# A change to a kernel

A Trainium2 kernel in raw Bass. Each change is traced through the code before it is run; then its result is given, and at the end why.

## The inputs

From the reference program:

~~~python
kernel_name = 'mk_seq_postln_d1_jaxref_r4_c45933'
_drawn_inputs = setup_inputs
def setup_inputs(seed: int=0):
    np.random.seed(seed)
    _w = jnp.asarray
    def _L0_attn_setup():
        import jax, jax.numpy as jnp
        import numpy as np
        K_FACTOR = 0.5
        key = jax.random.key(seed)
        k1, k2, k3, k4 = jax.random.split(key, 4)
        B, S, H, I = (1, 512, 1024, 2752)
        x = jax.random.normal(k1, (B, S, H), dtype=jnp.float32)
        w_gate = jax.random.normal(k2, (I, H), dtype=jnp.float32) * 0.02
        w_up = jax.random.normal(k3, (I, H), dtype=jnp.float32) * 0.02
        w_down = jax.random.normal(k4, (H, I), dtype=jnp.float32) * 0.02
        return {'x': x, 'w_gate': w_gate, 'w_up': w_up, 'w_down': w_down}
    _L0_attn_in = _L0_attn_setup()
    def _L0_ffn_setup():
        import jax, jax.numpy as jnp
        import numpy as np
        LORA_SCALING = 1.0 / 2.0
        def _qlora_linear(x, wq, A, B):
            w = jnp.tile(wq, (1, 4))
            base = x @ w.T
            lora = x @ A.T @ B.T
            return base + lora * LORA_SCALING
        key = jax.random.key(seed)
        ks = jax.random.split(key, 10)
        d, h, r = (1024, 2752, 2)
        return {'x': jax.random.normal(ks[0], (16, 1, d), dtype=jnp.float32), 'w1q': jax.random.normal(ks[1], (h, d // 4), dtype=jnp.float32) * 0.02, 'a1': jax.random.normal(ks[2], (r, d), dtype=jnp.float32) * 0.02, 'b1': jax.random.normal(ks[3], (h, r), dtype=jnp.float32) * 0.02, 'w3q': jax.random.normal(ks[4], (h, d // 4), dtype=jnp.float32) * 0.02, 'a3': jax.random.normal(ks[5], (r, d), dtype=jnp.float32) * 0.02, 'b3': jax.random.normal(ks[6], (h, r), dtype=jnp.float32) * 0.02, 'w2q': jax.random.normal(ks[7], (d, h // 4), dtype=jnp.float32) * 0.02, 'a2': jax.random.normal(ks[8], (r, h), dtype=jnp.float32) * 0.02, 'b2': jax.random.normal(ks[9], (d, r), dtype=jnp.float32) * 0.02}
    _L0_ffn_in = _L0_ffn_setup()
    _d = {'L0_attn_x': _L0_attn_in['x'], 'L0_attn_w_gate': _L0_attn_in['w_gate'], 'L0_attn_w_up': _L0_attn_in['w_up'], 'L0_attn_w_down': _L0_attn_in['w_down'], 'L0_ffn_w1q': _L0_ffn_in['w1q'], 'L0_ffn_a1': _L0_ffn_in['a1'], 'L0_ffn_b1': _L0_ffn_in['b1'], 'L0_ffn_w3q': _L0_ffn_in['w3q'], 'L0_ffn_a3': _L0_ffn_in['a3'], 'L0_ffn_b3': _L0_ffn_in['b3'], 'L0_ffn_w2q': _L0_ffn_in['w2q'], 'L0_ffn_a2': _L0_ffn_in['a2'], 'L0_ffn_b2': _L0_ffn_in['b2']}
    _x0 = _d['L0_attn_x']
    _d['L0_attn_x'] = jax.random.normal(jax.random.fold_in(jax.random.key(seed), 1), (2, 1024, 1024), dtype=_x0.dtype)
    del _x0
    return _d
def setup_inputs(seed=0):
    import zlib
    import numpy as np
    out = dict(_drawn_inputs(seed))
    spreads = {}
    factors = {'L0_ffn_a1': 8.0,
     'L0_ffn_b1': 8.0,
     'L0_ffn_a3': 8.0,
     'L0_ffn_b3': 8.0,
     'L0_ffn_a2': 8.0,
     'L0_ffn_b2': 8.0}
    for name, (base, spread) in spreads.items():
        noise = np.random.default_rng([zlib.crc32(name.encode()), seed]).standard_normal(out[name].shape)
        drawn = base * np.exp(spread * noise) if base else spread * noise
        out[name] = jnp.asarray(drawn.astype(out[name].dtype))
    for name, factor in factors.items():
        out[name] = (out[name] * factor).astype(out[name].dtype)
    return out
~~~

## The kernel

This version passes the check below. Parts that the changes do not touch are left out, as marked.

~~~python
from contextlib import ExitStack
import concourse.bass as bass
from concourse import mybir
F32 = mybir.dt.float32
F32R = mybir.dt.float32r
I8 = mybir.dt.int8
I32 = mybir.dt.int32
ALU = mybir.AluOpType
ACT = mybir.ActivationFunctionType
AX = mybir.AxisListType
P = 128
TOK, H, I = 2048, 1024, 2752
TB = 512
NB = TOK // TB
NT = TB // P
KH = H // P
CW = 512
WIDTHS = (CW, CW, CW, CW, 384, 320)
NJ = len(WIDTHS)
FIRST = [sum(WIDTHS[:j]) for j in range(NJ)]
assert sum(WIDTHS) == I
EW = 344
KEEP_FROM = I // 2
NC = -(-I // P)
TAIL = I - (NC - 1) * P
SQ = 32
GROUPS = P // SQ
RING = 5
SETS = [list(range(FIRST[j] // P, -(-(FIRST[j] + WIDTHS[j]) // P))) for j in range(NJ)]
ROUNDS = 6
BIG = 1.0e30
EPS = 1e-5
NG = NJ * KH
ND = 2 * NC
Y_ROWS = NT * H // TB
YC = NC - Y_ROWS
J_Y = next(j for j in range(NJ) if SETS[j][-1] >= YC)
J_ORDER = list(range(J_Y, NJ)) + list(range(J_Y - 1, -1, -1))
D_ORDER = [c for j in J_ORDER for c in SETS[j][::-1]]
Y_USED = 2 * (NC - SETS[J_Y][0])
assert TAIL == P // 2 and sorted(D_ORDER) == list(range(NC))
J_LAST = [J_Y - 1] + [j for j in J_ORDER if j != J_Y - 1]
D_LAST = [c for j in J_LAST for c in SETS[j][::-1]]
Y_USED_LAST = Y_USED + 2 * len(SETS[J_Y - 1])
XF_BANKS = ((4, 6, 5), (2, 3, 7), (5, 6, 7))
FOLDED = [(0, 0), (0, 1), (1, 0), (1, 1), (0, 2), (1, 2), (2, 0), (2, 1), (2, 2)]
Q4 = 4
HQ = H // Q4
KQ = HQ // P
IQ = I // Q4
CQ = -(-IQ // P)
LASTQ = IQ - (CQ - 1) * P
PAIR = 2 * LASTQ
R = 2
LORA = 0.5
STEPS = (CQ - 1) * Q4 + Q4 // 2
IB = (CQ - 1) * Q4 * P + Q4 // 2 * PAIR
T2 = PAIR
LR = T2 + R
assert T2 % 32 == 0 and LR <= P
NW2 = 2 * CQ
UP = 32
QUAD = (0, UP, 2 * UP, 3 * UP)
LX = QUAD[-1] + 3 * R
PAIRS = STEPS // 2
FOLDS = 2 * CQ
SENT_0 = (16, 20, 24, 32, 36, 43)
CAST_0 = (21, 25, 29, 37, 41, 47)
A_AT, A_LAST = (8, 11, 12, 13), (6, 8, 10, 12)
TOKENS_AT, TOKENS_LAST = (14, 15, 21, 24), (13, 14, 21, 25)
STORE_AT, STORE_LAST = (19, 22, 30, 31), (19, 23, 28, 32)
def sent_at(b, n):
    first = SENT_0 if b == 0 else [KH * (j + 2) - 1 for j in range(NJ)]
    at = [(j, n - f) for j, f in enumerate(first)]
    twos = {2: (0, 1), 3: (2, 3)}
    ones = {2: (0,), 3: (1,), 4: (2,), 5: (3,)}
    return [(j, k, (twos if b == 0 or j == NJ - 1 else ones).get(k, ())) for j, k in at if 0 <= k < GROUPS + 2]
def cast_at(b, n):
    first = CAST_0 if b == 0 else [KH * (j + 2) + (6 if j < NJ - 1 else 4) for j in range(NJ)]
    return [(j, n - f) for j, f in enumerate(first) if f <= n < f + NT]
def width(j):
    return WIDTHS[j]
def d_order(b):
    return D_ORDER if b < NB - 1 else D_LAST
def gate_at(b):
    return 0 if b == 0 else 2 * NG + (2 * NG + ND) * (b - 1)
def up_at(b):
    return NG if b == 0 else gate_at(b) + NG + ND
def down_at(b):
    return gate_at(b + 1) + (NG if b < NB - 1 else 0)
LAST_D = down_at(NB - 1)
USED2 = LAST_D + ND
def rows_of(c):
    return P if c < CQ - 1 else PAIR
def rows2_of(c):
    return P if c < CQ - 1 else LR
def steps_of(c):
    return Q4 if c < CQ - 1 else Q4 // 2
def number(h, p, bb):
    return 2 * PAIRS * h + 2 * p + bb
def ends(p):
    return p % 2 == 1 or p == PAIRS - 1
def place(m):
    c = m // Q4
    return c, m - Q4 * c, rows_of(c)
class Steps:
    def __init__(self, eng, sem):
        self.eng, self.sem, self.base, self.n, self.outer = eng, sem, 0, 0, []
    def mark(self, ins):
        ins.then_inc(self.sem, 1)
        self.n += 1
        return self
    def done(self):
        self.eng.wait_ge(self.sem, self.base + self.n)
    def done_apart(self, passed):
        self.done()
        self.eng.sem_inc(passed, 1)
    def loop(self, i, per):
        self.outer.append((self.base, self.n))
        self.base, self.n = self.base + self.n + i * per, 0
    def end(self, per, count):
        assert self.n == per, (self.n, per)
        base, n = self.outer.pop()
        self.base, self.n = base, n + per * count
def program(nc, xT, xtok, wg, wu, wd, w13, w2, a13, arow, a2, b1, b3, out):
    x1 = nc.dram_tensor("x1", (NB, P, NT, H), F32, kind="Internal").ap()
    folded = nc.dram_tensor("folded", (3, P, NT * HQ), F32, kind="Internal").ap()
    turning = nc.dram_tensor("turning", (NB, NJ, P, NT * CW), F32, kind="Internal").ap()
    with ExitStack() as ctx:
        def sem(name):
            return ctx.enter_context(nc.semaphore(name))
        room = 212600
        arena = ctx.enter_context(nc.sbuf_tensor("arena", [P, room], I8))
        start = nc.sbuf_base - room if nc.sbuf_base >= room else 0
        at = {"next": start}
        def sb(name, shape, dt, size, offset=None):
            n = size
            for d in shape[1:]:
                n *= d
            o = at["next"] if offset is None else offset
            if offset is None:
                at["next"] = -(-(o + n) // 32) * 32
                assert at["next"] <= start + room, (name, at["next"] - start)
            at[name] = o
            return nc.alloc_sbuf_tensor_at(name, shape, dt, offset=o)
        v = sb("v", [P, NT, I], F32, 4)
        hTh = sb("hTh", [P, NC * TB], F32R, 4)
        hTl = sb("hTl", [P, NC * TB], F32R, 4)
        squares = sb("squares", [P, NC * TB], F32, 4, offset=at["hTh"])
        landed = sb("landed", [P, NC * TB], F32, 4, offset=at["hTl"])
        s0 = sb("s0", [P, NT * I], F32, 4, offset=at["hTh"])
        w0 = sb("w0", [P, NT * I], F32, 4, offset=at["hTl"])
        xTh = sb("xTh", [P, KH, TB], F32R, 4)
        xTl = sb("xTl", [P, KH, TB], F32R, 4)
        wh = sb("wh", [P, RING * CW], F32R, 4)
        wl = sb("wl", [P, RING * CW], F32R, 4)
        x_in_place = sb("x_in_place", [P, KH, TB], F32, 4, offset=at["xTl"])
        w_in_place = sb("w_in_place", [P, RING * CW], F32, 4, offset=at["wl"])
        sgn = sb("sgn", [P, NT, I], I8, 1)
        junkd = sb("junkd", [P, I], I8, 1)
        junka = sb("junka", [P, I // 2], I8, 1)
        ident = sb("ident", [P, P], F32, 4)
        y = sb("y", [P, NT, H], F32, 4, offset=at["hTh"] + YC * TB * 4)
        scr = sb("scr", [P, I // 2], F32, 4)
        mags = sb("mags", [P, NT, NJ], F32, 4)
        tc = sb("tc", [P, 2, NT], F32, 4)
        lc = sb("lc", [P, 2, NT], F32, 4)
        hc = sb("hc", [P, 2, NT], F32, 4)
        le = sb("le", [P, 2, NT], F32, 4)
        qa = sb("qa", [P, 2, NT], F32, 4)
        qb = sb("qb", [P, 2, NT], F32, 4)
        negt = sb("negt", [P, NT], F32, 4)
        ssum = sb("ssum", [P, 2, 2], F32, 4)
        sadd = sb("sadd", [P, 2], F32, 4)
        cand = sb("cand", [P, 16], F32, 4)
        top8 = sb("top8", [P, 8], F32, 4)
        pick = sb("pick", [P, 8], F32, 4)
        iota8 = sb("iota8", [P, 8], F32, 4)
        flag = sb("flag", [P, 1], F32, 4)
        bit = sb("bit", [P, NT], I32, 4)
        taken = sb("taken", [P, NT], I32, 4)
        carry = sb("carry", [P, 1], F32, 4)
        stats = sb("stats", [P, NT, 2, 6], F32, 4)
        mv = sb("mv", [P, NT, 2], F32, 4)
        ve = sb("ve", [P, NT], F32, 4)
        mhalf = sb("mhalf", [P, NT], F32, 4)
        rstd = sb("rstd", [P, NT], F32, 4)
        nbias = sb("nbias", [P, NT], F32, 4)
        dots = sb("dots", [P, NB - 1, NT, 2, R], F32, 4)
        xt = (sb("xt0", [P, H], F32, 4, offset=at["scr"]), sb("xt1", [P, H], F32, 4, offset=at["junkd"]))
        assert at["junkd"] + 4 * H <= at["ident"]
        junkx = sb("junkx", [P, H], I8, 1, offset=at["scr"] + 4 * H)
        assert at["scr"] + 5 * H <= at["mags"]
        over = {"at": at["v"]}
        def put(name, shape, dt):
            n = 4
            for d in shape[1:]:
                n *= d
            o = over["at"]
            over["at"] = -(-(o + n) // 32) * 32
            return sb(name, shape, dt, 4, offset=o)
        w2h = put("w2h", [P, CQ, H], F32R)
        b13 = put("b13", [P, IB], F32R)
        a13s = put("a13s", [P, KH, LX], F32)
        a2raw = put("a2raw", [P, STEPS, R], F32)
        split_b = put("split_b", [P, 2], F32)
        split_x = put("split_x", [P, 2], F32)
        rep = put("rep", [P, 2, NT, P], F32)
        assert over["at"] <= at["hTh"]
        over["at"] = at["xTh"]
        w2l = put("w2l", [P, CQ, H], F32R)
        w2_in_place = sb("w2_in_place", [P, CQ, H], F32, 4, offset=at["w2l"])
        xa = put("xa", [P, 2, H], F32)
        assert over["at"] <= at["wh"]
        over["at"] = at["hTh"]
        xsh = put("xsh", [P, 2, KQ, TB], F32R)
        xsl = put("xsl", [P, 2, KQ, TB], F32R)
        lx = put("lx", [P, 2, TB], F32R)
        acc = put("acc", [P, 2, R, TB], F32)
        assert over["at"] <= at["y"]
        over["at"] = at["hTl"]
        hq0h = put("hq0h", [P, CQ, TB], F32R)
        hq0l = put("hq0l", [P, CQ, TB], F32R)
        hq1h = put("hq1h", [P, CQ, TB], F32R)
        w13l = put("w13l", [P, 2, 2, 512], F32R)
        assert over["at"] <= at["xTh"]
        over["at"] = at["wh"]
        hq1l = put("hq1l", [P, CQ, TB], F32R)
        w13h = put("w13h", [P, 2, 2, 512], F32R)
        assert over["at"] <= at["sgn"]
        hqh, hql = (hq0h, hq1h), (hq0l, hq1l)
        fold = (sb("fold0", [P, CQ, TB], F32, 4, offset=at["hq0l"]), sb("fold1", [P, CQ, TB], F32, 4, offset=at["hq1l"]))
        w13_in_place = sb("w13_in_place", [P, 2, 2, 512], F32, 4, offset=at["w13l"])
        ya = (sb("ya0", [P, 2, H], F32, 4, offset=at["w13l"]), sb("ya1", [P, 2, H], F32, 4, offset=at["w13h"]))
        over["at"] = at["sgn"]
        x1T = put("x1T", [P, 2, KH, P], F32)
        xf = put("xf", [P, KQ, P], F32)
        rep2 = put("rep2", [P, NT, P], F32)
        assert over["at"] <= at["ident"]
        over["at"] = at["sgn"]
        sg = put("sg", [P, 2, TB], F32)
        h2 = put("h2", [P, 2, TB], F32)
        over["at"] = at["sgn"]
        braw = put("braw", [P, IB], F32)
        assert over["at"] <= at["ident"]
        over["at"] = at["scr"]
        rest = put("rest", [P, TB], F32)
        sel = put("sel", [P, R, LR], F32)
        assert over["at"] <= at["mags"]
        halves = sb("halves", [P, KH // 2, P], F32, 4, offset=at["rest"])
        def down_done(name, h):
            c = (at[name] - at[h]) // (TB * 4)
            assert c <= YC
            return LAST_D + 2 * (NC - c)
        def y_tile(b, t):
            return ya[t // 2][:, t % 2, :] if b % 2 == 0 else y[:, t, :]
        psum = ctx.enter_context(nc.psum_tensor("banks", [P, 8, 512], F32))
        banks = [psum[:, i, :] for i in range(8)]
        raw_in = [sem(f"raw_in{i}") for i in range(RING)]
        w13_in = [[sem(f"w13_in{i}{w}") for w in range(2)] for i in range(2)]
        x_raw = [sem(f"x_raw{i}") for i in range(KH)]
        x_hi, x_lo = sem("x_hi"), sem("x_lo")
        w2_raw = [sem(f"w2_raw{i}") for i in range(NW2)]
        w2_hi, w2_lo = sem("w2_hi"), sem("w2_lo")
        hi_done, lo_done, pe_used = sem("hi_done"), sem("lo_done"), sem("pe_used")
        g_done, g_freed = sem("g_done"), sem("g_freed")
        u0_copied, w0_ready = sem("u0_copied"), sem("w0_ready")
        u_done, u_freed = sem("u_done"), sem("u_freed")
        squares_done, t_hi, t_lo = sem("squares_done"), sem("t_hi"), sem("t_lo")
        t_out = sem("t_out")
        t_in = [sem(f"t_in{i}") for i in range(2)]
# ... lines 272 to 285 left out
        a_in, tok_done, xf_out, xf_in = sem("a_in"), sem("tok_done"), sem("xf_out"), sem("xf_in")
# ... lines 287 to 297 left out
        FRONT, BACK = slice(0, NT - 1), slice(NT - 1, NT)
        def ring(n, cols=CW):
            return slice(n % RING * CW, n % RING * CW + cols)
        J_A = next(j for j in range(NJ) if FIRST[j] + width(j) > I - H)
        def in_chunk(j, t):
            o = NT * FIRST[j] + t * width(j)
            return slice(o, o + width(j))
        def cols(j):
            return slice(FIRST[j], FIRST[j] + width(j))
        def h_part(h, j, g):
            n = len(SETS[j]) * P
            o = SETS[j][0] * TB + g * n
            return h[:, o:o + n]
        def h_tile(h, c, g):
            j = next(j for j in range(NJ) if c in SETS[j])
            m = c - SETS[j][0]
            return h_part(h, j, g)[:, m * P:(m + 1) * P]
        @block.sync
        def _(sp):
            def load(n, src, cols):
                if n >= RING:
                    sp.wait_ge(pe_used, n - RING + 1)
                sp.sem_inc(passed_sp, 1)
                sp.dma_start(w_in_place[:, ring(n, cols)], src).then_inc(raw_in[n % RING], 16)
            def load_gu(w, base, i):
                load(base + i, w[i, :, 0:width(i // KH)], width(i // KH))
            def load_x(b, k):
                if b:
                    sp.wait_ge(pe_used, gate_at(b) - KH + k + 1)
                sp.sem_inc(passed_sp, 1)
                sp.dma_start(x_in_place[:, k, :], xT[b, :, k * TB:(k + 1) * TB]).then_inc(x_raw[k], 16)
# ... lines 329 to 343 left out
            def load_a_row(b, c):
                sp.wait_ge(squares_done, NT * NJ * b)
                sp.sem_inc(passed_sp, 1)
                sp.dma_start(v[:, c, I - H:I], arow[:, c, :]).then_inc(a_in, 16)
            def load_tokens(b, t):
                n = NT * b + t
                sp.wait_ge(x1_out, 16 * NT * (b + 1))
                if n >= 2:
                    sp.sem_inc(passed_sp, 1)
                    sp.wait_ge(xf_out, 16 * (n - 1))
                sp.sem_inc(passed_sp, 1)
                sp.dma_start(xt[n % 2][:, :], x1[b, :, t, :]).then_inc(xt_in[n % 2], 16)
            def store_folded(b, t):
                n = NT * b + t
                sp.wait_ge(tok_done, n + 1)
                sp.sem_inc(passed_sp, 1)
                sp.dma_start(folded[b, :, t * HQ:(t + 1) * HQ], xt[n % 2][:, 0:HQ]).then_inc(xf_out, 16)
            def tokens_at(b, i, a_at, store_at, load_at):
                if i in a_at:
                    load_a_row(b, a_at.index(i))
                if i in store_at:
                    store_folded(b - 2, store_at.index(i))
                if i in load_at:
                    load_tokens(b - 2, load_at.index(i))
            def load_gate(b):
                for i in range(NG):
                    load_gu(wg, gate_at(b), i)
                    if b >= 2:
                        tokens_at(b, i, A_AT, STORE_AT, TOKENS_AT)
                    if b == 1:
                        send_squares(0, i)
# ... lines 375 to 381 left out
            def load_up(b):
                for i in range(NG):
                    load_gu(wu, up_at(b), i)
                    if b:
                        send_squares(b, i)
                    if b < NB - 1 and i >= NG - 3:
                        load_x(b + 1, i - (NG - 3))
            def load_d(b, d):
                c, n = d_order(b)[d // 2], d % 2
                load(down_at(b) + d, wd[c * P:(c + 1) * P, n * 512:(n + 1) * 512], CW)
            def x_tiles(b):
                sp.wait_ge(pe_used, down_at(b) + (Y_USED if b < NB - 1 else Y_USED_LAST))
                sp.sem_inc(passed_sp, 1)
                sp.dma_start(y[:, :, :], xtok[b, :, :, :]).then_inc(x_in, 16)
# ... lines 396 to 404 left out
            def load_w2(d):
                rows = rows2_of(d // 2)
                sp.dma_start(w2_in_place[0:rows, d // 2, (d % 2) * 512:(d % 2 + 1) * 512],
                             w2[d // 2, 0:rows, (d % 2) * 512:(d % 2 + 1) * 512]).then_inc(w2_raw[d], 16)
            def load_small():
                sp.wait_ge(t_hi, NT * NJ * NB)
                sp.dma_start(a13s[:, :, :], a13).then_inc(small_in, 16)
                sp.dma_start(a2raw[:, :, :], a2).then_inc(small_in, 16)
            def load_b(g, half):
                sp.wait_ge(b_zero, 1)
                for i, src in ((0, b1), (1, b3)):
                    r0 = UP * (2 * half + i) + R * g
                    sp.dma_start(braw[r0:r0 + R, :], src).then_inc(b_in, 16)
            def load_xa(b, t):
                sp.wait_ge(x1_out, 16 * NT * (b + 1))
                sp.sem_inc(passed_sp, 1)
                if t < 2:
                    sp.wait_ge(xf_turned, (6, 9)[t])
                else:
                    sp.wait_ge(x1t_done, t - 1)
                sp.sem_inc(passed_sp, 1)
                sp.dma_start(xa[:, (t + 1) % 2, :], x1[b, :, t, :]).then_inc(xa_in[t % 2], 16)
            def load_xf(b):
                sp.wait_ge(xf_out, 16 * NT * (b + 1))
                sp.sem_inc(passed_sp, 1)
                if b == 2:
                    sp.wait_ge(xf_turned, 2)
                    sp.sem_inc(passed_sp, 1)
                sp.dma_start(xa[:, b % 2, :], folded[b, :, :]).then_inc(xf_in, 16)
            def load_13(h, p):
                n = PAIRS * h + p
                if n >= 2:
                    sp.wait_ge(w13_used, n - 1)
                else:
                    sp.wait_ge(pe_used, LAST_D + Y_USED_LAST)
                if h and p < 2:
                    sp.sem_inc(passed_sp, 1)
                    sp.wait_ge(out_done, 16 * NT * (2 * h - 1))
                for w in range(2):
                    sp.sem_inc(passed_sp, 1)
                    sp.dma_start(w13_in_place[:, n % 2, w, :], w13[p, w, :, :]).then_inc(w13_in[n % 2][w], 16)
# ... lines 446 to 458 left out
            for d in range(ND):
                load_d(NB - 1, d)
                send_squares(NB - 1, NG + d)
                tokens_at(NB, d, A_LAST, STORE_LAST, TOKENS_LAST)
                if d == 5:
                    sp.wait_ge(pe_used, LAST_D)
# ... lines 465 to 502 left out
            def less(hi, lo, landed, done):
                nc.gpsimd.tensor_tensor(lo, landed, hi.bitcast(F32), ALU.subtract).then_inc(done, 1)
            def low(n, hi, lo, landed):
                pool.wait_ge(hi_done, n + 1)
                less(hi, lo, landed, lo_done)
            def low_gu(base, i):
                s = ring(base + i, width(i // KH))
                low(base + i, wh[:, s], wl[:, s], w_in_place[:, s])
            def low_x(b, k):
                pool.wait_ge(x_hi, KH * b + k + 1)
                less(xTh[:, k, :], xTl[:, k, :], x_in_place[:, k, :], x_lo)
            def low_d(b, d):
                n = down_at(b) + d
                s = ring(n)
                if d_order(b)[d // 2] < NC - 1:
                    low(n, wh[:, s], wl[:, s], w_in_place[:, s])
                else:
                    pool.wait_ge(lo_done, n)
                    low(n, wh[TAIL:P, s], wh[TAIL:P, s], w_in_place[TAIL:P, s])
                    pool.wait_ge(lo_done, n + 1)
            def gate_times_up(j, t):
                w = w0[:, in_chunk(j, t)]
                pool.wait_ge(u0_copied, 4 * j + t + 1)
                nc.gpsimd.tensor_tensor(w, w, s0[:, in_chunk(j, t)], ALU.mult).then_inc(w0_ready, 1)
            def low_gate(b):
                for i in range(NG):
                    if b and i < KH:
                        low_x(b, i)
                    low_gu(gate_at(b), i)
                    if b == 1 and KH <= i < KH + NT:
                        gate_times_up(NJ - 1, i - KH)
            def inv_std(n, whole=slice(0, NT)):
                pool.wait_ge(ve_ready, n + 1)
                nc.gpsimd.tensor_tensor(rstd[:, whole], ve[:, whole], mhalf[:, whole], ALU.pow).then_inc(rstd_ready, 1)
# ... lines 537 to 557 left out
            def low_13(h, p):
                n = PAIRS * h + p
                for w in range(2):
                    pool.wait_ge(w13_hi, 2 * n + w + 1)
                    less(w13h[:, n % 2, w, :], w13l[:, n % 2, w, :], w13_in_place[:, n % 2, w, :], w13_lo)
            def low_q(h, c, bb):
                rows = rows_of(c)
                pool.wait_ge(qh_done, FOLDS * h + 2 * c + bb + 1)
                nc.gpsimd.tensor_tensor(hql[bb][0:rows, c, :], fold[bb][0:rows, c, :], hqh[bb][0:rows, c, :].bitcast(F32),
                                        ALU.subtract).then_inc(ql_done, 1)
            def pairs(h):
                for p in range(PAIRS):
                    if p < PAIRS - 1:
                        low_13(h, p + 1)
                    if p and ends(p - 1):
                        low_q(h, (p - 1) // 2, 1)
                    if ends(p):
                        low_q(h, p // 2, 0)
                low_q(h, CQ - 1, 1)
# ... lines 577 to 589 left out
            def high(landed, count, hi, piece):
                act.wait_ge(landed, count)
                nc.scalar.copy(hi, piece).then_inc(hi_done, 1)
            def high_ring(n, cols):
                high(raw_in[n % RING], 16 * (n // RING + 1), wh[:, ring(n, cols)], w_in_place[:, ring(n, cols)])
            def high_gu(base, i):
                high_ring(base + i, width(i // KH))
            def high_d(b, d):
                high_ring(down_at(b) + d, CW)
            def high_x(b, k):
                act.wait_ge(x_raw[k], 16 * b + 16)
                nc.scalar.copy(xTh[:, k, :], x_in_place[:, k, :]).then_inc(x_hi, 1)
            def evac(b, j):
                if b >= 2 and j == J_A:
                    act.wait_ge(tok_done, NT * (b - 1))
                for t in range(NT):
                    if t < NT - 1:
                        act.wait_ge(g_done, 3 * NJ * b + 3 * j + t + 1)
                    else:
                        act.wait_ge(pe_used, gate_at(b) + KH * (j + 1))
                    if b == 1:
                        act.wait_ge(u_freed, 8 + 4 * j + t + 1)
                    dst = s0[:, in_chunk(j, t)] if b == 0 else v[:, t, cols(j)]
                    nc.scalar.activation(dst, banks[2 * t + j % 2][:, 0:width(j)], ACT.Silu).then_inc(g_freed, 1)
            def gate(b):
                for j in range(NJ):
                    for i in range(KH):
                        if j == 0:
                            high_x(b, i)
                        high_gu(gate_at(b), KH * j + i)
                        if i == 2 and j:
                            evac(b, j - 1)
                        if b >= 2:
                            turned(b - 1, NG + KH * j + i)
# ... lines 624 to 638 left out
            def turned(b, n):
                for j, g in cast_at(b, n):
                    if g == 0:
                        act.wait_ge(t_in[j % 2], 16 * GROUPS * (NJ // 2 * b + j // 2 + 1))
                    nc.scalar.copy(h_part(hTh, j, g), h_part(landed, j, g)).then_inc(t_hi, 1)
            def up(b):
                for j in range(NJ):
                    for i in range(KH):
                        high_gu(up_at(b), KH * j + i)
                        turned(b, KH * j + i)
                    if j == 1:
                        norm(b - 1)
            def norm(b):
                act.wait_ge(nb_ready, b + 1)
                for t in range(NT):
                    norm_tile(t, y[:, t, :])
                for t in range(NT):
                    send_tile(b, t, y[:, t, :], x1[b, :, t, :], x1_out)
            def norm_tile(t, whole):
                nc.scalar.activation(whole, whole, ACT.Identity, scale=rstd[:, t:t + 1],
                                     bias=nbias[:, t:t + 1]).then_inc(norm_done, 1)
            def send_tile(n, t, whole, dst, sent):
                act.wait_ge(norm_done, NT * n + t + 1)
                act.dma_start(dst, whole).then_inc(sent, 16)
            def norm_x1(b, t):
                norm_tile(t, y[:, t, :])
                send_tile(b, t, y[:, t, :], x1[b, :, t, :], x1_out)
            def norm_out(b, t):
                norm_tile(t, y_tile(b, t))
                send_tile(NB + b, t, y_tile(b, t), out[b, :, t, :], out_done)
            def copy_u(j):
                for t in range(NT):
                    if t < NT - 1:
                        act.wait_ge(u_done, 3 * j + t + 1)
                    else:
                        act.wait_ge(pe_used, up_at(0) + KH * (j + 1))
                    nc.scalar.copy(w0[:, in_chunk(j, t)], banks[2 * t + j % 2][:, 0:width(j)]).then_inc(u0_copied, 1)
            def up_0(i):
                high_gu(up_at(0), i)
                if i % KH == 2 and i >= KH:
                    copy_u(i // KH - 1)
# ... lines 680 to 689 left out
            def gate_1():
                for j in range(NJ):
                    for i in range(KH):
                        if j == 0:
                            high_x(1, i)
                        high_gu(gate_at(1), KH * j + i)
                        if i == 2 and j:
                            evac(1, j - 1)
                        if i == 2 and j == 0:
                            copy_u(NJ - 1)
                        turned(0, KH * j + i)
            def down_then_up(b):
                for d in range(3):
                    high_d(b - 1, d)
                    if b == 1:
                        turned(0, NG + d)
                evac(b, NJ - 1)
                high_d(b - 1, 3)
                ahead = iter(range(4, ND))
                search(b, lambda: high_d(b - 1, next(ahead)), (0, 2, 2, 1, 1, 1))
                for d in ahead:
                    high_d(b - 1, d)
                up(b)
# ... lines 713 to 729 left out
            def high_13(h, p):
                n = PAIRS * h + p
                for w in range(2):
                    act.wait_ge(w13_in[n % 2][w], 16 * (n // 2 + 1))
                    if n == 0 and w == 0:
                        act.wait_ge(pe_used, USED2)
                    nc.scalar.copy(w13h[:, n % 2, w, :], w13_in_place[:, n % 2, w, :]).then_inc(w13_hi, 1)
            def high_xf(b, k):
                act.wait_ge(xf_turned, FOLDED.index((b, k)) + 1)
                nc.scalar.copy(xsh[:, b % 2, k, :], banks[XF_BANKS[b][k]]).then_inc(xs0_hi, 1)
            def turned_x(i):
                act.wait_ge(x1t_done, i + 1)
                if i >= 2:
                    act.wait_ge(t1_done, i - 1)
                    act.wait_ge(l_fold, i - 1)
                for n in range(2):
                    nc.scalar.copy(x1T[:, i % 2, 4 * n:4 * n + 4, :].rearrange("p k t -> p (k t)"), banks[5 + n])\
                        .then_inc(x1t_ready, 1)
            def high_q(h, c, bb):
                rows = rows_of(c)
                act.wait_ge(f_done, FOLDS * h + 2 * c + bb + 1)
                nc.scalar.copy(hqh[bb][0:rows, c, :], fold[bb][0:rows, c, :]).then_inc(qh_done, 1)
# ... lines 752 to 809 left out
        def _(dve):
            st = Steps(dve, dve_s)
            es = Steps(dve, exact_s)
            EXACT = 2 + 31 * (5 + NT) + NT + 1 + NT * (1 + 7 * (I // EW))
            V = nc.vector
# ... lines 815 to 817 left out
            def step(ins):
                st.mark(ins)
            def take_gate_0():
                for j in range(NJ):
                    for t in range(NT):
                        dve.wait_ge(g_freed, 8 + 4 * j + t + 1)
                        s = s0[:, in_chunk(j, t)]
                        step(V.scalar_tensor_tensor(out=v[:, t, cols(j)], in0=s, scalar=-1.0, in1=s,
                                                    op0=ALU.mult, op1=ALU.max, accum_out=mags[:, t, j:j + 1]))
            def take_gate(b, j):
                for t in range(NT):
                    dve.wait_ge(g_freed, 8 + 4 * NJ * b + 4 * j + t + 1)
                    s = v[:, t, cols(j)]
                    step(V.tensor_scalar(sgn[:, t, cols(j)], s, 0.0, 2.0, ALU.is_ge, ALU.mult))
                    st.done()
                    step(V.scalar_tensor_tensor(out=s, in0=s, scalar=-1.0, in1=s, op0=ALU.mult, op1=ALU.max,
                                                accum_out=mags[:, t, j:j + 1]))
# ... lines 835 to 849 left out
            def say_probe():
                st.done()
                V.tensor_scalar(negt[:], tc[:, 0, :], -1.0, None, ALU.mult).then_inc(probe, 1)
# ... lines 853 to 865 left out
            def search(b):
# ... lines 867 to 895 left out
                Q = I // 2
# ... lines 897 to 983 left out
            def take_down(b1, n):
                dve.wait_ge(x_in, 16 * (b1 + 1))
                for t in range(NT):
                    if t < NT - 1:
                        dve.wait_ge(d_done, 6 * b1 + 3 * n + t + 1)
                    else:
                        dve.wait_ge(pe_used, down_at(b1) + ND - 1 + n)
                    s = y[:, t, n * 512:(n + 1) * 512]
                    V.tensor_tensor(s, banks[2 * t + n][:, :], s, ALU.add).then_inc(d_evac, 1)
                dve.wait_ge(d_evac, 8 * b1 + 4 * (n + 1))
            def norm_sums(n, tile, tiles=range(NT), whole=slice(0, NT)):
                for t in tiles:
                    for i in range(2):
                        step(V.bn_stats(stats[:, t, i, :], tile(t)[:, i * 512:(i + 1) * 512]))
                    st.done_apart(passed_dve)
                    step(V.bn_aggr(mv[:, t, :], stats[:, t, :, :].rearrange("p n s -> p (n s)")))
                if tiles[-1] == whole.stop - 1:
                    st.done()
                    if n:
                        dve.wait_ge(norm_done, NT * min(n, 2 * NB - 1))
                        dve.sem_inc(passed_dve, 1)
                    V.tensor_scalar(ve[:, whole], mv[:, whole, 1], EPS, None, ALU.add).then_inc(ve_ready, 1)
            def norm_bias(n, whole=slice(0, NT)):
                dve.wait_ge(rstd_ready, n + 1)
                V.scalar_tensor_tensor(out=nbias[:, whole], in0=mv[:, whole, 0], scalar=-1.0, in1=rstd[:, whole], op0=ALU.mult,
                                       op1=ALU.mult).then_inc(nb_ready, 1)
            def masked(b, j):
                for t in range(NT):
                    s, g = v[:, t, cols(j)], sgn[:, t, cols(j)]
                    st.done()
                    step(V.scalar_tensor_tensor(out=s, in0=s, scalar=tc[:, 0, t:t + 1], in1=s, op0=ALU.is_ge,
                                                op1=ALU.mult))
                    st.done()
                    step(V.scalar_tensor_tensor(out=s, in0=g, scalar=-1.0, in1=s, op0=ALU.add, op1=ALU.mult))
# ... lines 1018 to 1055 left out
            def turned(b, j):
                for g in range(NT):
                    dve.wait_ge(t_hi, NT * (NJ * b + j) + g + 1)
                    V.tensor_tensor(h_part(hTl, j, g), h_part(landed, j, g), h_part(hTh, j, g).bitcast(F32),
                                    ALU.subtract).then_inc(t_lo, 1)
            def mask_w0(j):
                for t in range(NT):
                    w = w0[:, in_chunk(j, t)]
                    dve.wait_ge(w0_ready, 4 * j + t + 1)
                    V.scalar_tensor_tensor(out=w, in0=v[:, t, cols(j)], scalar=tc[:, 0, t:t + 1], in1=w,
                                           op0=ALU.is_ge, op1=ALU.mult).then_inc(u_freed, 1)
# ... lines 1067 to 1098 left out
            def fill(part, value):
                step(V.memset(part, value))
                st.done()
# ... lines 1102 to 1115 left out
            def replicate(to, b):
                for i in range(2):
                    for g in range(3):
                        part = to[:, :, 2 * UP * i:2 * UP * (i + 1)].rearrange("p t (w c) -> p t w c", w=2)
                        V.tensor_copy(part[:, :, :, R * g:R * (g + 1)], dots[:, b, :, :, :]).then_inc(rep_ready, 1)
# ... lines 1121 to 1134 left out
            def low_xf(b, k):
                dve.wait_ge(xs0_hi, 2 * b + k + 1)
                V.tensor_tensor(xsl[:, b % 2, k, :], banks[XF_BANKS[b][k]], xsh[:, b % 2, k, :].bitcast(F32), ALU.subtract)\
                    .then_inc(xs0_ready, 1)
# ... lines 1139 to 1198 left out
            def sums_done():
                st.done()
                dve.sem_inc(acc_ready, 1)
            def low_rank_h(b):
                hi, lo = hqh[b % 2][T2:LR, CQ - 1, :], hql[b % 2][T2:LR, CQ - 1, :]
                dve.wait_ge(t2_done, b + 1)
                if b >= 2:
                    dve.wait_ge(e_done, 2 * NT * (b - 1))
                st.done()
                step(V.tensor_copy(hi, banks[4][T2:LR, :]))
                st.done()
                V.tensor_tensor(lo, banks[4][T2:LR, :], hi.bitcast(F32), ALU.subtract).then_inc(t2_ready, 1)
            def take_out(b, t):
                if t == 0:
                    dve.wait_ge(y_in[b % 2], (32, 16)[b % 2] * (b // 2 + 1))
                for n in range(2):
                    dve.wait_ge(e_done, 2 * NT * b + 2 * t + n + 1)
                    s = y_tile(b, t)[:, n * 512:(n + 1) * 512]
                    V.tensor_tensor(s, banks[2 * (t % 2) + n][:, :], s, ALU.add).then_inc(e_evac, 1)
            def pairs(h):
                for p in range(PAIRS):
                    for bb in range(2):
                        pair(h, p, bb)
                        if p == PAIRS - 1:
                            sums_done()
# ... lines 1224 to 1260 left out
            def three(dst, ah, al, bh, bl, start, stop):
                nc.tensor.matmul(dst, ah, bh, start=start, stop=False)
                nc.tensor.matmul(dst, ah, bl, start=False, stop=False)
                return nc.tensor.matmul(dst, al, bh, start=False, stop=stop)
# ... lines 1265 to 1280 left out
            def silu_taken(b, n):
                pe.wait_ge(g_freed, 4 * NJ * (b + 1) + n)
                pe.sem_inc(passed_pe, 1)
            def copied(n):
                pe.wait_ge(u0_copied, n)
            def taken_up(b, n):
                pe.wait_ge(u_freed, 8 + 4 * NJ * b + n)
                pe.sem_inc(passed_pe, 1)
            def gate(b):
                def freed(j, t):
                    if b and j < 2:
                        taken_up(b - 1, 4 * (NJ - 2 + j) + t + 1)
                    pe.wait_ge(g_freed, 4 * NJ * b + 4 * j + t + 1)
                for j in range(NJ):
                    chunk(b, gate_at(b), j, g_done, lambda t: freed(j, t), j == 0)
            def gate_1():
                def freed(j, t):
                    if j < 2:
                        copied(4 * (NJ - 2 + j) + t + 1)
                    else:
                        pe.wait_ge(g_freed, 4 * NJ + 4 * j + t + 1)
                for j in range(NJ):
                    chunk(1, gate_at(1), j, g_done, lambda t: freed(j, t), j == 0)
            def up_0():
                for j in range(NJ):
                    chunk(0, up_at(0), j, u_done,
                          lambda t: silu_taken(0, 4 * j + t + 1) if j < 2 else copied(4 * (j - 2) + t + 1))
            def up(b):
                def waits(j, t):
                    if j < 2:
                        pe.wait_ge(d_evac, 8 * (b - 1) + 4 * j + t + 1)
                        pe.sem_inc(passed_pe, 1)
                    pe.wait_ge(u_freed, 4 * NJ * b + 4 * j + t + 1)
                for j in range(NJ):
                    chunk(b, up_at(b), j, u_done, lambda t: waits(j, t))
# ... lines 1316 to 1367 left out
            def turn_x(i):
                pe.wait_ge(xa_in[i % 2], 16 * (i // 2 + 1))
                if i == 0:
                    pe.wait_ge(xs0_ready, 3 * KQ)
                else:
                    pe.wait_ge(x1t_ready, 2 * i)
                for k in range(KH):
                    ins = nc.tensor.transpose(banks[5 + k // 4][:, (k % 4) * P:(k % 4 + 1) * P],
                                              xa[:, (i + 1) % 2, k * P:(k + 1) * P], ident[:, :])
                ins.then_inc(x1t_done, 1)
            def low_rank(i):
                t = i
                pe.wait_ge(x1t_ready, 2 * (i + 1))
                pe.sem_inc(passed_pe, 1)
                if t == 0:
                    pe.wait_ge(l_ready, 3)
                    pe.sem_inc(passed_pe, 1)
                for k in range(KH):
                    ins = nc.tensor.matmul(banks[7][0:LX, t * P:(t + 1) * P], a13s[:, k, :], x1T[:, i % 2, k, :],
                                           start=k == 0, stop=k == KH - 1)
                ins.then_inc(t1_done, 1)
# ... lines 1389 to 1443 left out
            def low_rank_h(b):
                pe.wait_ge(acc_ready, b + 1)
                pe.sem_inc(passed_pe, 1)
                if b % 2 == 0:
                    pe.wait_ge(s_done, number(b // 2, PAIRS - 1, 1) + 1)
                else:
                    pe.wait_ge(t2_ready, b)
                pe.sem_inc(passed_pe, 1)
                for r in range(R):
                    ins = nc.tensor.matmul(banks[4][0:LR, :], sel[:, r, :], acc[:, b % 2, r, :], start=r == 0, stop=r == R - 1)
                ins.then_inc(t2_done, 1)
            def down_2(b):
                h, bb = b // 2, b % 2
                def bank_waits(t):
                    if bb == 0 and t < 2:
                        pe.wait_ge(h_done, number(h, PAIRS - 1, 0) + 1)
                    else:
                        pe.wait_ge(e_evac, 2 * (NT * b + t - 1))
                    pe.sem_inc(passed_pe, 1)
                def product(t, n, c):
                    rows, w, tt = rows2_of(c), slice(n * 512, (n + 1) * 512), slice(t * P, (t + 1) * P)
                    ins = three(banks[2 * (t % 2) + n][:, :], hqh[bb][0:rows, c, tt], hql[bb][0:rows, c, tt], w2h[0:rows, c, w],
                                w2l[0:rows, c, w], c == 0, c == CQ - 1)
                    if c == CQ - 1:
                        ins.then_inc(e_done, 1)
                def all_but_last(t, n):
                    for c in range(CQ - 1):
                        product(t, n, c)
                def turn_next(t):
                    if b == 0 and t == 0:
                        for k in range(KQ + 1):
                            turn_folded(2, k)
                    if b == 1:
                        turn_x(t)
                def low_rank_next(t):
                    if b == 1:
                        low_rank(t)
# ... lines 1481 to 1520 left out
def kernel(L0_attn_x, L0_attn_w_gate, L0_attn_w_up, L0_attn_w_down, L0_ffn_w1q, L0_ffn_a1, L0_ffn_b1, L0_ffn_w3q,
# ... lines 1522 to 1526 left out
    def turned(a):
        return np.ascontiguousarray(np.asarray(a).T)
    xT = np.ascontiguousarray(x.reshape(NB, TB, KH, P).transpose(0, 3, 2, 1)).reshape(NB, P, KH * TB)
    xtok = np.ascontiguousarray(x.reshape(NB, NT, GROUPS, SQ, H).transpose(0, 1, 3, 2, 4)).reshape(NB, P, NT, H)
    def by_piece(w):
        w = np.asarray(w).T.reshape(KH, P, I)
        out = np.zeros((NG, P, CW), w.dtype)
        for j in range(NJ):
            out[KH * j:KH * (j + 1), :, :width(j)] = w[:, :, FIRST[j]:FIRST[j] + width(j)]
        return out
    def by_step(a):
        rest = a.shape[1:]
        a = a.reshape(Q4, IQ, *rest)
        out = np.zeros((CQ, Q4, P, *rest), a.dtype)
        out[:CQ - 1] = a[:, :(CQ - 1) * P].reshape(Q4, CQ - 1, P, *rest).swapaxes(0, 1)
        flat = out[CQ - 1].reshape(Q4 * P, *rest)
        for q in range(Q4):
            at = q * LASTQ
            flat[at:at + LASTQ] = a[q, (CQ - 1) * P:]
        return out.reshape(CQ, Q4 * P, *rest)
# ... lines 1547 to 1552 left out
    def low_b(b):
        return np.ascontiguousarray(by_step(np.asarray(b)).reshape(CQ * Q4 * P, R)[:IB].T)
# ... lines 1555 to 1576 left out
    aps = [nc.dram_tensor(n, a.shape, F32, kind="ExternalInput").ap() for n, a in arrays.items()]
    o = nc.dram_tensor("out_y", (NB, P, NT, H), F32, kind="ExternalOutput").ap()
# ... lines 1579 to 1583 left out
~~~

## The check

Each version is built for the chip and then run in the instruction-level simulator with its race detector on. The run must end, and the outputs must be finite and agree with the reference within bounds. A version can fail by a data race, a semaphore race, a deadlock, NaN or inf, wrong values, a read of memory that it has not written, or a refusal by the build. The simulator fills memory that was never written with NaN and refuses most reads of bytes that still belong to an earlier tile.

## Change 1, to the kernel above

~~~diff
--- before.py
+++ after.py
@@ -67,8 +67,8 @@
 SENT_0 = (16, 20, 24, 32, 36, 43)
 CAST_0 = (21, 25, 29, 37, 41, 47)
 A_AT, A_LAST = (8, 11, 12, 13), (6, 8, 10, 12)
-TOKENS_AT, TOKENS_LAST = (14, 15, 21, 24), (13, 14, 21, 25)
-STORE_AT, STORE_LAST = (19, 22, 30, 31), (19, 23, 28, 32)
+TOKENS_AT, TOKENS_LAST = (14, 15, 21, 24), (13, 14, 24, 28)
+STORE_AT, STORE_LAST = (19, 22, 30, 31), (22, 25, 30, 35)
 def sent_at(b, n):
     first = SENT_0 if b == 0 else [KH * (j + 2) - 1 for j in range(NJ)]
     at = [(j, n - f) for j, f in enumerate(first)]
~~~

### Trace

1. The diff has one hunk of two constants. `TOKENS_LAST` goes from (13, 14, 21, 25) to (13, 14, 24, 28). `STORE_LAST` goes from (19, 23, 28, 32) to (22, 25, 30, 35). Both are used in `tokens_at(NB, d, A_LAST, STORE_LAST, TOKENS_LAST)`, inside `for d in range(ND)` on the sync queue. They touch `xt0`, `xt1`, `folded`, and the semaphores `xt_in`, `xf_out`, `tok_done`, `x1_out`. No shape changes.

2. Range of d. I = 2752 and P = 128 give NC = 22 and ND = 44. All new indices are at most 35, so each of the four stores and four loads is still issued once. `a_at.index(i)` and the others find unique values.

3. Order of loads and stores on the queue. The call is b = NB = 4, so the folded block is 2 and n = 8..11. New order: load 8 at d=13, load 9 at 14, store 8 at 22, load 10 at 24, store 9 at 25, load 11 at 28, store 10 at 30, store 11 at 35. `load_tokens` waits `xf_out >= 16*(n-1)`: load 10 needs 144, meaning stores 0..8, nine stores. Store 8 stands at 22, before 24. Load 11 needs 160, stores 0..9; store 9 is at 25, before 28. No wait precedes its own producer on this queue.

4. Can the `xf_out` wait be met by a different increment? Before load 10 only stores 0..8 have been issued, a total of exactly 144, so the wait requires all of them complete. Before load 11 only 0..9 are issued, a total of 160, again exact. In the old order store 8 at 19, load 10 at 21, store 9 at 23, load 11 at 25 had the same alternation. The sequence of token operations is therefore identical; their places among the weight loads move.

5. Does a delayed load stall a consumer that gates an earlier ring load? Load of weight d waits `pe_used >= LAST_D + d - 4`. Load 10 at d=24 follows weight loads 0..24. A cycle would require PE work before matmul step about 20 to depend on token tile 10. Similarly, load 11 at 28 must not be needed by PE work before step about 24. The consumer order, `tokens` and the DVE program around the last down pass, is left out. What is printed: ACT runs `high_d` per piece, Pool runs `low_d`; the ring load for piece 25 comes after load 10 on the queue. Load 10 itself waits only for store 8, issued at 22.

6. Does a delayed store hold someone? Store 8 waits `tok_done >= 9`, store 9 waits 10, store 10 waits 11, store 11 waits 12. Stores 8 and 9, whose loads are not moved, wait no longer than before for their producers. Its dependants on this queue are load 10, load 11 and `load_xf(2)`, which waits `xf_out >= 192` after this loop. `load_xf` is reached later on the same queue in the visible definitions.

7. Does something in DVE or Pool between depend on a later load at an earlier piece? The turn of squares in the last block is also on sync: `send_squares(NB - 1, NG + d)` with n = 48 + d. `sent_at(3, n)` has first = 15, 23, 31, 39, 47, 55, with k under 6. For j=5, n = 55..60, hence d = 7..12. j=4 has n = 47..52, d = 0..4. All sends end by d=12, ahead of the first moved item. `cast_at(3, n)` for j=5 starts at 8*7+4 = 60 and ends at 63, so d = 12..15. DVE's `turned` for set 5 waits `t_hi`, and these casts precede d=22 too. The DVE does not feed ring pieces, because highs are on ACT and lows on Pool.

8. Could the first `down` matmuls depend on DVE's `t_lo` for a set behind token 10 or 11 in DVE program order? `t_lo` gates D_LAST order: SETS[J_Y-1] first, then the rest. J_Y: Y_ROWS = 8, YC = 14; SETS[3] is 12..15, so J_Y = 3. J_LAST = 2, 3, 4, 5, 1, 0. SETS[2] = 8..11 are d 0..7, set 3 d 8..15, set 4 d 16..21, set 5 (19..21) d 22..27 and so on. If DVE subtracted set 5 only after token tile 10, PE at d=22 would wait; PE reaching 22 is needed only for load d >= 27, and load 10 comes at 24. Load 11 comes at 28 and weight load 28 needs `pe_used` of 24, meaning d 0..23 consumed. If `t_lo` for set 5 stood behind token 11 this would cycle, but casts at d 12..15 and token tiles at 13 onward suggest set 5 first; the DVE schedule is left out, so this remains a modest risk.

9. Are the `xt` buffers overlaid with something reused? `xt0` lies on `scr`, `xt1` on `junkd`. `load_13`, `load_small` and `braw` (at `sgn`, reaching towards `ident`, so over `xt1`) are ordered by gates such as `b_zero`. Zeroing `braw` is in left-out lines. If it is ordered by `xf_out`, the shift is harmless.

10. `x_tiles(3)` waits `pe_used >= LAST_D + Y_USED_LAST`; Y_USED = 2*(22-12) = 20, plus 8 gives 28. Its place is in left-out lines. The store and load do not touch `y`, and `x1` block 2 was written before, guarded by `x1_out >= 192`.

11. The riskiest moved access is load 11 into `xt1` at d=28, closed by `sp.wait_ge(xf_out, 16 * (n - 1))` with its exact count. Relative order of all token DMAs is kept, and the producers do not depend on later ring loads in the printed lines. The forecast is a pass, with a residual hang risk from the hidden DVE order.

Verdict before the run: it passes the check (chance of passing: 82 in 100).

### Result

The version passed the check. It also gave the right result on a Trainium2 chip.

## Why change 1 passed

A near version failed with a semaphore race:

~~~text
SemaphoreRace: SP (I-2322) waits for semaphore $182 xf_out >= 144, which can be met by SP (I-2305) (incremented it to 144) and also by SP (I-2318) (incremented it to 160): on hardware the wait may pass after either.
~~~

From that version to this one:

~~~diff
--- before.py
+++ after.py
@@ -68,5 +68,5 @@
 CAST_0 = (21, 25, 29, 37, 41, 47)
 A_AT, A_LAST = (8, 11, 12, 13), (6, 8, 10, 12)
-TOKENS_AT, TOKENS_LAST = (14, 15, 21, 24), (13, 14, 25, 28)
+TOKENS_AT, TOKENS_LAST = (14, 15, 21, 24), (13, 14, 24, 28)
 STORE_AT, STORE_LAST = (19, 22, 30, 31), (22, 25, 30, 35)
 def sent_at(b, n):
~~~

The rule comes from the checker's message: a wait must not be reachable by an increment of its semaphore that it did not count, unless that increment is ordered after the wait or after the increments that the wait counted. `load_tokens` waits `xf_out >= 16 * (n - 1)` before it refills `xt[n % 2]`. In the last pass n runs from 8 to 11, so the third load waits for 144 and the fourth for 160.

`tokens_at` tests `if i in store_at` before `if i in load_at`. When both lists name the same d, the store is issued first. The near version had the third load at 25, and `STORE_LAST` also has 25. Store 9, which raises `xf_out` to 160, was therefore already issued when the wait for 144 stood. The message names those two increments, 144 and 160. The DMA page states that DMA completion is not FIFO per issuing engine, so 144 would not show that store 8's read of `xt0` had finished.

With 24 in `TOKENS_LAST`, only stores 0 to 8 are issued before that wait, and their full total is 144. Load 11 at 28 follows store 9 at 25 and precedes store 10 at 30, so 160 is exact too. `tok_done` at n + 1 orders each store after its tile is folded. The run ended, so the later places starve no consumer of a weight piece, and the result was also right on the chip.

The trace in hindsight. The forecast was right. Steps 3 and 4 decided it: load 10 at 24 lies before store 9 at 25, so 144 is an exact total; load 11 at 28 lies before store 10 at 30, so 160 is exact.

Step 9 is false where it places `braw` "reaching towards `ident`, so over `xt1`". IB is 5*512 + 192 = 2752, so `braw` takes 11008 bytes, exactly the 4*2752 bytes of `sgn`, and ends where `junkd` and `xt1` begin. `rep2`, placed after 9216 bytes and ending at 11264, does reach 256 bytes into it.

Steps 5, 7 and 8 rested on the left-out DVE and token order. Step 9 also guessed at the gates. The completed run settles the open doubt about a hang.

To carry over. When the issue places of paired loads and stores on one queue are moved, list the increments already issued at each wait, with the branch order at equal indices: the wait is safe where their full total equals the waited count, or where each increment beyond it is ordered after the counted ones.
